# A change to a kernel

A Trainium2 kernel in raw Bass. Each change is traced through the code before it is run; then its result is given, and at the end why.

## The inputs

The reference program's inputs, by name, type and shape:

~~~text
x: float32 [16, 256, 256]
ctx_1024: float32 [16, 77, 256]
L0_xattn_Wq: float32 [256, 256]
L0_xattn_bq: float32 [256]
L0_xattn_Wk: float32 [256, 256]
L0_xattn_bk: float32 [256]
L0_xattn_Wv: float32 [256, 256]
L0_xattn_bv: float32 [256]
L0_xattn_Wo: float32 [256, 256]
L0_xattn_bo: float32 [256]
L0_ffn_gate_w: float32 [8, 256]
L0_ffn_lb_bias: float32 [8]
L0_ffn_w1: float32 [8, 256, 256]
L0_ffn_w2: float32 [8, 256, 256]
L0_ffn_cfc: float32 [256, 256]
L0_ffn_cproj: float32 [256, 256]
~~~

## The kernel

This version passes the check below. Parts that the changes do not touch are left out, as marked.

~~~python
from contextlib import ExitStack
import concourse.bass as bass
import numpy as np
from concourse import mybir
F32 = mybir.dt.float32
BF16 = mybir.dt.bfloat16
I32 = mybir.dt.int32
U32 = mybir.dt.uint32
ALU = mybir.AluOpType
ACT = mybir.ActivationFunctionType
AX = mybir.AxisListType
P = 128
NK = 77
NH = 16
DH = 16
D = 256
KC = D // P
T = 2
TOK = T * P
E = 8
SW = 80
# ... lines 22 to 30 left out
EXPERTS = E + 1
# ... lines 32 to 34 left out
        self.sem, self.per = sem, per
    def at(self, b, k=None):
        k = self.per if k is None else max(k, 0)
        value = (b + 1) * self.per + k
        return max(value, 0) if isinstance(value, int) else value
def xattn_moe_kernel(nc, x, ctx_in, wq, wk, wv, wo, bq, bk, bv, bo, gate_w, lb_bias, w1, w2, cfc, cproj,
                     ident_in, head_of_in, iota_in, out):
    NB = x.shape[0]
    sw_dram = nc.dram_tensor("sw_scratch", [E, TOK], F32, kind="Internal").ap()
    with ExitStack() as stack:
        def sb(name, shape, dt=F32):
            return stack.enter_context(nc.sbuf_tensor(name, shape, dt))
# ... lines 47 to 49 left out
        def sig(name, per=1):
            signals.append(Signal(stack.enter_context(nc.semaphore(name)), per))
            return signals[-1]
        def plain(name):
            return stack.enter_context(nc.semaphore(name))
        wq_sb, wk_sb, wv_sb, wo_sb = (sb(n, [P, KC, D]) for n in ("wq_sb", "wk_sb", "wv_sb", "wo_sb"))
        w1_sb = sb("w1_sb", [P, E + 1, KC, D])
        w2_sb = sb("w2_sb", [P, E + 1, KC, D])
        gate_sb = sb("gate_sb", [P, KC, E])
        bq_sb, bk_sb = sb("bq_sb", [P, KC]), sb("bk_sb", [P, KC])
        bv_sb = sb("bv_sb", [NK, D])
        bo_sb = sb("bo_sb", [P, D])
        lb_sb = sb("lb_sb", [P, E])
# ... lines 63 to 69 stand in the diff
        kT = sb("kT", [P, KC, NB, NK])
        k_diag = sb("k_diag", [P, KC, GH, NK])
        v_pad = sb("v_pad", [NK, NB, NH // 2, 3 * DH])
        ln_stats, ln_mv, ln_rstd = sb("ln_stats", [P, T, 6]), sb("ln_mv", [P, T, 2]), sb("ln_rstd", [P, T])
        ln_veps, ln_minus, ln_shift = (sb(f"ln_{n}", [P, T]) for n in ("veps", "minus", "shift"))
        xn = sb("xn", [P, T, D])
        xnT = sb("xnT", [P, KC, TOK])
        qT = sb("qT", [P, KC, TOK])
        S = sb("S", [P, 2, T, NH, NK])
        top8 = sb("top8", [P, T, NH, 8])
        top_sum, beyond = sb("top_sum", [P, T, NH]), sb("beyond", [P, T, NH])
        tau = sb("tau", [P, 2, T, NH])
        over = sb("over", [P, 2, T, NH, NK])
        attn = sb("attn", [P, T, NH, NK])
        signs = sb("signs", [P, 2, T, NH, SW], BF16)
        fold_a, fold_b = sb("fold_a", [P, T, NH, SW // 2], BF16), sb("fold_b", [P, T * NH, SW // 4], BF16)
# ... lines 86 to 93 stand in the diff
        xb = sb("xb", [P, 2, T, D])
        x1 = sb("x1", [P, 2, T, D])
        f_stats, f_mv, f_rstd = sb("f_stats", [P, T, 6]), sb("f_mv", [P, T, 2]), sb("f_rstd", [P, T])
        f_veps, f_minus, f_shift = (sb(f"f_{n}", [P, T]) for n in ("veps", "minus", "shift"))
        x1n = wv_sb
# ... lines 99 to 106 stand in the diff
        sw_all = sb("sw_all", [P, 2, E, TOK])
        ctx_sb = sw_all[0:NK].rearrange("p a e n -> p (a e n)").rearrange("p (b d) -> p b d", d=D)
        g = sb("g", [P, 2, KC, TOK])
        hid = sb("hid", [P, 2, KC, TOK])
        ctxT = hid[:, 0].rearrange("p k n -> p (k n)")[:, 0:KC * 2 * NK].rearrange("p (k n) -> p k n", k=KC)
        y = wk_sb
        s_ps = ps("s_ps", [P, SB, BANK])
        h_ps = ps("h_ps", [P, 2, KC, TOK])
        y_ps = ps("y_ps", [P, T, D])
        m_ps = ps("m_ps", [P, 2, BANK])
        w_att, w_ffn, consts, spare_step = (plain(n) for n in ("w_att_loaded", "w_ffn_loaded", "consts_set",
                                                               "spare_step"))
        x_loaded = [plain(f"x_loaded_{p}") for p in range(2)]
        ctx_loaded, more_loaded = plain("ctx_loaded"), plain("more_loaded")
        sw_stored, sw_spread, out_stored = sig("sw_stored", 16), sig("sw_spread", 16), sig("out_stored", 16)
        ctxT_done, ctxT_taken = sig("ctxT_done"), sig("ctxT_taken")
        k_done, k_taken = sig("k_done"), sig("k_taken")
        v_done, v_taken = sig("v_done"), sig("v_taken")
        xT_done, xT_taken = sig("xT_done", T), sig("xT_taken", T)
        q_done, q_taken = sig("q_done", KC), sig("q_taken", KC)
        o_done, o_taken = sig("o_done", T), sig("o_taken", T)
        count_done, count_taken = sig("count_done"), sig("count_taken")
        wo_done, x1_done = sig("wo_done", T), sig("x1_done", T)
        x1T_done, x1T_taken = sig("x1T_done", T), sig("x1T_taken", T)
        logits_done, logits_sigm = sig("logits_done"), sig("logits_sigm")
        swT_done, swT_taken = sig("swT_done"), sig("swT_taken")
        k_diag_ready = sig("k_diag_ready")
        s_front, s_done, s_taken = sig("s_front", T), sig("s_done", T), sig("s_taken", T)
        veps_ready, rstd_ready, shift_ready = sig("veps_ready", T), sig("rstd_ready"), sig("shift_ready")
        xn_ready = sig("xn_ready", T)
        ln_chain = sig("ln_chain", 2 * T)
        top_chain = sig("top_chain", 2 * T)
        guess_chain = sig("guess_chain", 4 * T)
        tau_first, tau_ready = sig("tau_first", T), sig("tau_ready", ROUNDS)
# ... lines 141 to 154 stand in the diff
            return 8 * b + 16
        def rt(r, t):
            return r * T + t + 1
        def row(ap, n):
            return ap.rearrange("(a n) -> a n", a=1).broadcast_to([n, ap.shape[0]])
        def chunked(w):
            return w.rearrange("(k p) n -> p k n", p=P)
        waits_stood = plain("waits_stood_dve")
        def stand(eng):
            eng.sem_inc(waits_stood, 1)
        block = stack.enter_context(nc.Block())
        PAIRS = NB // 2
        N_ATT_LOADS = 4 + 8
        N_CONSTS = 7
        def turns(eng, turn, first=None):
            if first is not None:
                first()
            for b in range(NB + 3):
                turn(b, b % 2, 1 - b % 2, new=b < NB, mid=1 <= b < NB + 1, late=2 <= b < NB + 2, old=b >= 3,
                     ahead=b < NB - 1)
        @block.sync
        def _(sp):
# ... lines 177 to 180 left out
            def spread_weights(f, p):
# ... lines 182 to 185 left out
                if f < 2:
                    sp.wait_ge(ctxT_done.sem, ctxT_done.at((f + 1) * PAIRS // 2 - 1))
                sp.dma_start(sw_all[:, p],
                             sw_dram.rearrange("(a e) n -> a (e n)", a=1).broadcast_to([P, E * TOK])
# ... lines 190 to 193 left out
            def turn(b, p, q, new=False, late=False, old=False):
                if new:
                    load_x(b + 2, p)
                if late:
# ... lines 198 to 200 left out
            sp.dma_start(ctx_sb[:, 0:2], ctx_in[0:2].rearrange("b k d -> k b d")).then_inc(ctx_loaded, 16)
            sp.dma_start(x_sb[:, 0], x[0].rearrange("(t p) d -> p t d", p=P)).then_inc(x_loaded[0], 16)
            for dst, src in ((wk_sb, wk), (wv_sb, wv), (wq_sb, wq), (wo_sb, wo)):
                sp.dma_start(dst[:], chunked(src)).then_inc(w_att, 16)
            sp.dma_start(ctx_sb[:, 2:], ctx_in[2:].rearrange("b k d -> k b d")).then_inc(more_loaded, 16)
            sp.dma_start(x_sb[:, 1], x[1].rearrange("(t p) d -> p t d", p=P)).then_inc(x_loaded[1], 16)
            for b in range(NB + 3):
                turn(b, b % 2, 1 - b % 2, new=b < NB - 2, late=2 <= b < NB + 2, old=b >= 3)
            sp.wait_ge(out_stored.sem, out_stored.at(NB - 1))
        @block.gpsimd
        def _(pool):
# ... lines 212 to 218 stand in the diff
            pool.dma_start(w1_sb[:, E], chunked(cfc)).then_inc(w_ffn, 16)
            pool.dma_start(w2_sb[:, 0:E], w2.rearrange("e (k p) n -> p e k n", p=P)).then_inc(w_ffn, 16)
            pool.dma_start(w2_sb[:, E], chunked(cproj)).then_inc(w_ffn, 16)
            pool.dma_start(gate_sb[:], chunked(gate_w)).then_inc(w_ffn, 16)
            pool.wait_ge(consts, N_CONSTS)
            def new_rstd(b):
                pool.wait_ge(veps_ready.sem, veps_ready.at(b))
                pool.wait_ge(xn_ready.sem, xn_ready.at(b - 1))
                pool.tensor_tensor(ln_rstd[:], ln_veps[:], neg_half_pow[:], ALU.pow).then_inc(rstd_ready.sem, 1)
                pool.wait_ge(rstd_ready.sem, rstd_ready.at(b))
                pool.tensor_tensor(ln_shift[:], ln_minus[:], ln_rstd[:], ALU.mult).then_inc(shift_ready.sem, 1)
            def new_keys(b):
                pool.wait_ge(k_taken.sem, k_taken.at(b // 2))
                pool.wait_ge(s_done.sem, s_done.at(b - 1))
                pool.tensor_tensor(k_diag[:],
                                   kT[:, :, b].rearrange("p c (o k) -> p c o k", o=1).broadcast_to([P, KC, GH, NK]),
                                   head_of[:].rearrange("p (c h o) -> p c h o", c=1, o=1).broadcast_to([P, KC, GH, NK]),
                                   ALU.mult).then_inc(k_diag_ready.sem, 1)
            def new_residual(b, p):
                pool.wait_ge(x_loaded[p], x_loads(b))
                pool.wait_ge(x1_done.sem, x1_done.at(b - 2))
                pool.tensor_tensor(xb[:, p], x_sb[:, p],
                                   bo_sb[:].rearrange("p (o d) -> p o d", o=1).broadcast_to([P, T, D]),
                                   ALU.add).then_inc(xb_ready.sem, 1)
            def minus_tau(dst, p, t):
                return pool.tensor_tensor(dst, S[:, p, t],
                                          tau[:, p, t].rearrange("p (h o) -> p h o", o=1).broadcast_to([P, NH, NK]),
                                          ALU.subtract)
            def subtract(b, p, r, t):
                if r:
                    pool.wait_ge(tau_ready.sem, tau_ready.at(b, r))
                else:
                    pool.wait_ge(top_chain.sem, top_chain.at(b, 2 * t + 2))
                    pool.wait_ge(attn_checked.sem, attn_checked.at(b - 2))
                    pool.tensor_scalar(tau[:, p, t], top_sum[:, t], -1.0, 0.125, ALU.add, ALU.mult
                                       ).then_inc(guess_chain.sem, 1)
                    pool.wait_ge(guess_chain.sem, guess_chain.at(b, 4 * t + 1))
                    pool.tensor_tensor(beyond[:, t], top8[:, t, :, 7], tau[:, p, t], ALU.subtract
                                       ).then_inc(guess_chain.sem, 1)
                    pool.wait_ge(guess_chain.sem, guess_chain.at(b, 4 * t + 2))
                    pool.tensor_scalar(beyond[:, t], beyond[:, t], 0.0, 3.0 ** 0.5, ALU.max, ALU.mult
                                       ).then_inc(guess_chain.sem, 1)
                    pool.wait_ge(guess_chain.sem, guess_chain.at(b, 4 * t + 3))
                    pool.tensor_tensor(beyond[:, t], beyond[:, t], beyond[:, t], ALU.mult).then_inc(guess_chain.sem, 1)
                    pool.wait_ge(guess_chain.sem, guess_chain.at(b, 4 * t + 4))
                    pool.tensor_tensor(tau[:, p, t], tau[:, p, t], beyond[:, t], ALU.add).then_inc(tau_first.sem, 1)
                    pool.wait_ge(tau_first.sem, tau_first.at(b, t + 1))
                minus_tau(over[:, p, t], p, t).then_inc(over_ready.sem, 1)
            def mid_subtract(m, p, t):
                pool.wait_ge(tau_ready.sem, tau_ready.at(m))
# ... lines 269 to 278 stand in the diff
                pool.tensor_tensor(f_rstd[:], f_veps[:], neg_half_pow[:], ALU.pow).then_inc(f_rstd_ready.sem, 1)
# ... lines 280 to 285 stand in the diff
                                   half_pow[:], ALU.pow).then_inc(sw_ready.sem, 1)
            def turn(b, p, q, new=False, mid=False, late=False, old=False, ahead=True):
                if new:
                    new_keys(b)
                if mid:
                    for t in range(T):
                        subtract(b - 1, q, 2, t)
                if new and ahead:
                    new_rstd(b + 1)
                if mid:
                    for t in range(T):
                        subtract(b - 1, q, 3, t)
                if new:
                    for t in range(T):
                        subtract(b, p, 0, t)
                if mid:
                    for t in range(T):
                        mid_subtract(b - 1, q, t)
                    mid_tolerance(b - 1, q)
                if late:
# ... lines 306 to 313 stand in the diff
        @block.scalar
        def _(act):
            for dst, src in ((ident, ident_in), (head_of, head_of_in), (iota, iota_in),
                             (bq_sb, bq), (bk_sb, bk)):
                act.dma_start(dst[:], src).then_inc(w_att, 16)
            act.dma_start(bv_sb[:], row(bv, NK)).then_inc(w_att, 16)
            act.dma_start(bo_sb[:], row(bo, P)).then_inc(w_att, 16)
            act.dma_start(lb_sb[:], row(lb_bias, P)).then_inc(w_att, 16)
            act.wait_ge(w_att, 16 * N_ATT_LOADS)
            act.activation(sigm[:, 0, :], iota[:], ACT.Sigmoid)
            def pair(bank):
# ... lines 325 to 337 left out
            def pair_context(i):
                act.wait_ge(ctxT_done.sem, ctxT_done.at(i))
                act.wait_ge(v_done.sem, v_done.at(i - 1))
                act.activation(ctxT, h_ps[:, 0].rearrange("p c n -> p (c n)")[:, 0:KC * 2 * NK].rearrange(
                    "p (k n) -> p k n", k=KC), ACT.Copy).then_inc(ctxT_taken.sem, 1)
            def pair_keys(i):
                act.wait_ge(k_done.sem, k_done.at(i))
                for c in range(KC):
                    last = act.activation(kT[:, c, 2 * i:2 * i + 2, :],
                                          h_ps[:, 1, c, 0:2 * NK].rearrange("p (b n) -> p b n", b=2),
# ... lines 348 to 359 left out
            def new_scores(b, p, t):
                act.wait_ge(s_done.sem, s_done.at(b, t + 1))
                act.wait_ge(attn_checked.sem, attn_checked.at(b - 2))
                flat = S[:, p, t].rearrange("p h k -> p (h k)")
                act.activation(flat[:, 0:12 * NK].rearrange("p (a n) -> p a n", a=2), s_ps[:, 0:2, 0:6 * NK],
                               ACT.Copy, scale=DH ** -0.5)
                act.activation(flat[:, 12 * NK:], s_ps[:, 2, 0:4 * NK], ACT.Copy, scale=DH ** -0.5
                               ).then_inc(s_taken.sem, 1)
            def sign_relu(b, p, r, t):
                act.wait_ge(over_ready.sem, over_ready.at(b, rt(r, t)))
                if r < COUNTS:
                    if r:
                        act.wait_ge(signs_folded.sem, signs_folded.at(b, rt(r - 1, t)))
                    else:
                        act.wait_ge(signs_folded.sem, signs_folded.at(b - 2))
                    act.activation(signs[:, p, t, :, 0:NK], over[:, p, t], ACT.Sign).then_inc(sign_done.sem, 1)
                    act.wait_ge(sign_done.sem, sign_done.at(b, rt(r, t)))
# ... lines 377 to 383 stand in the diff
                    act.wait_ge(aT_done.sem, aT_done.at(m, n + 1))
                    act.wait_ge(o_done.sem, o_done.at(m, t))
                    act.activation(attnT[:, 4 * i:4 * i + 4, :],
                                   s_ps[0:NK, n % SB, :].rearrange("p (h n) -> p h n", h=4),
                                   ACT.Copy).then_inc(aT_taken.sem, 1)
                act.wait_ge(o_done.sem, o_done.at(m, t + 1))
                act.wait_ge(wo_done.sem, wo_done.at(m - 1))
                act.activation(OT[:, :, t * P:(t + 1) * P], pair(t), ACT.Copy).then_inc(o_taken.sem, 1)
            def late_turned(m, p):
                act.wait_ge(l1_done.sem, l1_done.at(m - 2))
                for t in range(T):
                    act.wait_ge(x1T_done.sem, x1T_done.at(m, t + 1))
                    act.activation(x1nT[:, p, :, t * P:(t + 1) * P], pair(t), ACT.Copy).then_inc(x1T_taken.sem, 1)
            def late_sigmoids(m):
                act.wait_ge(logits_done.sem, logits_done.at(m))
                act.wait_ge(w_ready.sem, w_ready.at(m - 1))
                act.activation(sigm[:].rearrange("p t e -> p (t e)"), m_ps[:, 0, 0:T * E],
                               ACT.Sigmoid).then_inc(logits_sigm.sem, 1)
            def late_roots(f):
                act.wait_ge(swT_done.sem, swT_done.at(f))
                act.wait_ge(sw_stored.sem, sw_stored.at(f - 1))
                act.activation(swT[:], m_ps[0:E, 1, 0:TOK], ACT.Copy).then_inc(swT_taken.sem, 1)
            def old_shared(f):
                act.wait_ge(l1_done.sem, l1_done.at(f, 1))
                act.activation(g[:, 0], h_ps[:, 0], ACT.Relu).then_inc(gated.sem, 1)
# ... lines 409 to 412 left out
            def turn(b, p, q, new=False, mid=False, late=False, old=False, ahead=True):
# ... lines 414 to 418 left out
                def keys_on(i):
                    if b < 2:
                        i += PAIRS // 2 * b
                        pair_keys(i)
                        if i < PAIRS - 1:
# ... lines 424 to 427 left out
                if new:
                    new_turned(b, 0)
                square(0)
                if new:
# ... lines 432 to 434 left out
                if mid:
                    sign_relu(b - 1, q, 2, 0)
                    sign_relu(b - 1, q, 2, 1)
                if new:
                    new_scores(b, p, 0)
                square(2)
                if new:
# ... lines 442 to 446 left out
                if late:
                    late_product(b - 2, 0)
                square(3)
                if mid:
                    sign_relu(b - 1, q, 3, 0)
                    sign_relu(b - 1, q, 3, 1)
                if late:
                    late_product(b - 2, 1)
                square(4)
                if new:
# ... lines 457 to 461 left out
                if late:
                    late_norm(b - 2, p)
                if late:
                    late_turned(b - 2, p)
                if mid:
                    mid_attention(b - 1, 0)
                square(6)
                if late:
                    late_sigmoids(b - 2)
                if mid:
                    mid_attention(b - 1, 1)
                square(7)
                if new and ahead:
                    new_norm(b + 1, q)
                keys_on(3)
                if new:
                    sign_relu(b, p, 1, 0)
                square(8)
                if new:
                    sign_relu(b, p, 1, 1)
                if late:
# ... lines 483 to 485 left out
        def _(pe):
            pe.wait_ge(w_att, 16 * N_ATT_LOADS)
            pe.wait_ge(consts, N_CONSTS)
            def late_roots(f):
                pe.wait_ge(sw_ready.sem, sw_ready.at(f))
                pe.wait_ge(x1T_taken.sem, x1T_taken.at(f))
                for t in range(T):
                    last = pe.transpose(m_ps[0:E, 1, t * P:(t + 1) * P], sw[:, t, :], ident[:])
                last.then_inc(swT_done.sem, 1)
            def pair_context(i):
# ... lines 496 to 501 left out
                for k in range(KC):
                    for j in range(2):
                        last = pe.transpose(turned[:, (2 * k + j) * NK:(2 * k + j + 1) * NK],
                                            ctx_sb[:, 2 * i + j, k * P:(k + 1) * P], ident[0:NK, 0:NK])
                last.then_inc(ctxT_done.sem, 1)
            def pair_keys(i):
                pe.wait_ge(ctxT_taken.sem, ctxT_taken.at(i))
                pe.wait_ge(k_taken.sem, k_taken.at(i - 1))
                for c in range(KC):
                    for k in range(KC):
                        last = pe.matmul(h_ps[:, 1, c, 0:2 * NK], wk_sb[:, k, c * P:(c + 1) * P],
                                         ctxT[:, k, :], start=(k == 0), stop=(k == KC - 1))
                last.then_inc(k_done.sem, 1)
            def pair_values(i):
                pe.wait_ge(v_taken.sem, v_taken.at(i - 1))
                for j in range(2):
                    for k in range(KC):
                        last = pe.matmul(y_ps[0:NK, j, :], ctxT[:, k, j * NK:(j + 1) * NK], wv_sb[:, k, :],
                                         start=(k == 0), stop=(k == KC - 1))
                last.then_inc(v_done.sem, 1)
            def new_turned(b, t):
# ... lines 523 to 525 left out
                else:
                    pe.wait_ge(gate_chain.sem, gate_chain.at(b - 3, 1))
# ... lines 528 to 537 left out
            def new_scores(b, t):
# ... lines 539 to 542 left out
                else:
                    pe.wait_ge(aT_taken.sem, aT_taken.at(b - 3))
                for c, r, h0, n, bank, col in ((0, 0, 0, 4, 0, 0), (0, 1, 0, 4, 1, 0), (1, 0, 0, 4, 2, 0),
                                               (1, 1, 2, 2, 0, 4), (1, 1, 0, 2, 1, 4)):
                    rows = slice(r * HALF, (r + 1) * HALF)
                    if (c, bank) == (1, 0):
                        pe.wait_ge(s_front.sem, s_front.at(b, t + 1))
                    last = pe.matmul(s_ps[:, bank, col * NK:(col + n) * NK], qT[rows, c, t * P:(t + 1) * P],
                                     k_diag[rows, c, h0:h0 + n, :].rearrange("p h k -> p (h k)"),
                                     start=True, stop=True)
                    if (c, bank) == (0, 0):
                        last.then_inc(s_front.sem, 1)
# ... lines 555 to 563 stand in the diff
                if new:
                    pe.wait_ge(s_taken.sem, s_taken.at(m + 2))
                else:
                    pe.wait_ge(gate_chain.sem, gate_chain.at(m - 1, 1))
                for i in range(4):
                    n = 4 * t + i
                    pe.wait_ge(aT_taken.sem, aT_taken.at(m, n - SB + 1))
                    for j in range(4):
                        last = pe.transpose(s_ps[0:NK, n % SB, j * P:(j + 1) * P], attn[:, t, 4 * i + j, :], ident[:])
                    last.then_inc(aT_done.sem, 1)
                for i in range(4):
                    pe.wait_ge(aT_taken.sem, aT_taken.at(m, 4 * t + i + 1))
                    for j in (0, 2, 1, 3):
# ... lines 577 to 579 left out
                        last = pe.matmul(m_ps[32 * quad:32 * quad + 32, t, c * P:(c + 1) * P], v_pad[:, m, h // 2, (h % 2) * DH:(h % 2 + 2) * DH],
# ... lines 581 to 595 left out
            def late_route(m, p):
                pe.wait_ge(w_ffn, 16 * 5)
                pe.wait_ge(x1T_taken.sem, x1T_taken.at(m))
                for t in range(T):
                    for k in range(KC):
                        last = pe.matmul(m_ps[:, 0, t * E:(t + 1) * E], x1nT[:, p, k, t * P:(t + 1) * P],
# ... lines 602 to 613 left out
            def layer2(f, i, late):
                e = ORDER[i]
                pe.wait_ge(hid_ready.sem, hid_ready.at(f, i + 1))
                if i == 0:
                    pe.wait_ge(y_ready.sem, y_ready.at(f - 1))
                    if late:
                        pe.wait_ge(count_taken.sem, count_taken.at(f + 1))
                for t in range(T):
                    for c in range(KC):
                        last = pe.matmul(y_ps[:, t, :], hid[:, i % 2, c, t * P:(t + 1) * P], w2_sb[:, e, c, :],
# ... lines 624 to 626 left out
            def turn(b, p, q, new=False, mid=False, late=False, old=False, ahead=True):
# ... lines 628 to 630 left out
                def l2(i):
                    if old:
                        layer2(b - 3, i, late)
# ... lines 634 to 637 left out
                if late:
                    late_unsettled(b - 2)
                if new:
                    new_turned(b, 0)
                l1(1)
                if new:
                    new_turned(b, 1)
                l2(0)
                if new:
                    new_queries(b)
                l1(2)
                if new:
# ... lines 650 to 652 left out
                if new:
                    new_scores(b, 1)
                if b < 2:
                    for i in range(PAIRS // 2 * b, PAIRS // 2 * (b + 1)):
# ... lines 657 to 659 left out
                        if i < PAIRS - 1:
                            pair_context(i + 1)
                l2(2)
                if late:
                    late_product(b - 2, 0, new)
# ... lines 665 to 667 left out
                if late:
                    late_product(b - 2, 1, new)
                if late:
# ... lines 671 to 674 left out
                if late:
                    late_turned(b - 2)
                l1(7)
                if late:
                    late_route(b - 2, p)
                l2(6)
                l1(8)
                l2(7)
                l2(8)
                if late:
                    late_roots(b - 2)
# ... lines 686 to 693 stand in the diff
            def norm_stats(b, t, src, stats, mv, minus, veps, chain, ready):
                dve.bn_stats(stats[:, t], src).then_inc(chain.sem, 1)
                dve.wait_ge(chain.sem, chain.at(b, 2 * t + 1))
                dve.bn_aggr(mv[:, t], stats[:, t]).then_inc(chain.sem, 1)
                dve.wait_ge(chain.sem, chain.at(b, 2 * t + 2))
                dve.tensor_scalar(minus[:, t:t + 1], mv[:, t, 0:1], -1.0, None, ALU.mult)
                dve.tensor_scalar(veps[:, t:t + 1], mv[:, t, 1:2], LN_EPS, None, ALU.add).then_inc(ready.sem, 1)
            def new_stats(b, p):
                dve.wait_ge(x_loaded[p], x_loads(b))
                dve.wait_ge(shift_ready.sem, shift_ready.at(b - 1))
                for t in range(T):
                    norm_stats(b, t, x_sb[:, p, t], ln_stats, ln_mv, ln_minus, ln_veps, ln_chain, veps_ready)
            def pair_values(i):
                dve.wait_ge(v_done.sem, v_done.at(i))
                for j in range(2):
                    dst = v_pad[:, 2 * i + j].rearrange("p a (u d) -> p a u d", u=3)
                    last = dve.tensor_tensor(dst[:, :, 0:3:2, :],
                                             y_ps[0:NK, j, :].rearrange("p (a u d) -> p a u d", u=2, d=DH),
                                             bv_sb[:].rearrange("p (a u d) -> p a u d", u=2, d=DH), ALU.add)
                last.then_inc(v_taken.sem, 1)
            def new_tau(b, p, t):
                dve.wait_ge(s_taken.sem, s_taken.at(b, t + 1))
                for h in range(NH):
# ... lines 717 to 719 left out
                dve.tensor_reduce(top_sum[:, t], top8[:, t], AX.X, ALU.add).then_inc(top_chain.sem, 1)
            def newton(b, p, r, between, gap=None):
                n0 = 4 * r
                if r == COUNTS:
                    for t in range(T):
                        dve.wait_ge(relu_done.sem, relu_done.at(b, rt(r, t)))
                        dve.tensor_reduce(fsum[:, t * NH:(t + 1) * NH], over[:, p, t], AX.X, ALU.add
# ... lines 727 to 729 left out
                    dve.scalar_tensor_tensor(step[:], fsum[:], -1.0, rden[:], ALU.add, ALU.mult
                                             ).then_inc(newton_chain.sem, 1)
                    dve.wait_ge(newton_chain.sem, newton_chain.at(b))
                    dve.scalar_tensor_tensor(flat(tau[:, p]), step[:], 2.0, flat(tau[:, p]), ALU.mult, ALU.add
                                             ).then_inc(tau_ready.sem, 1)
                    return
                for t in range(T):
                    dve.wait_ge(sign_done.sem, sign_done.at(b, rt(r, t)))
                    dve.tensor_tensor(fold_a[:, t], signs[:, p, t, :, 0:SW // 2], signs[:, p, t, :, SW // 2:], ALU.add
                                      ).then_inc(signs_folded.sem, 1)
                    dve.wait_ge(relu_done.sem, relu_done.at(b, rt(r, t)))
                    dve.tensor_reduce(fsum[:, t * NH:(t + 1) * NH], over[:, p, t], AX.X, ALU.add
# ... lines 742 to 746 left out
                dve.tensor_tensor(fold_b[:], halves[:, :, 0:SW // 4], halves[:, :, SW // 4:], ALU.add
# ... lines 748 to 750 left out
                dve.tensor_reduce(den[:, p], fold_b[:], AX.X, ALU.add).then_inc(newton_chain.sem, 1)
                dve.wait_ge(newton_chain.sem, newton_chain.at(b, n0 + 2))
                dve.reciprocal(rden[:], den[:, p]).then_inc(newton_chain.sem, 1)
                dve.wait_ge(newton_chain.sem, newton_chain.at(b, n0 + 3))
                dve.scalar_tensor_tensor(step[:], fsum[:], -1.0, rden[:], ALU.add, ALU.mult
                                         ).then_inc(newton_chain.sem, 1)
                dve.wait_ge(newton_chain.sem, newton_chain.at(b, n0 + 4))
                dve.scalar_tensor_tensor(flat(tau[:, p]), step[:], 2.0, flat(tau[:, p]), ALU.mult, ALU.add
                                         ).then_inc(tau_ready.sem, 1)
            def flat(ap):
                return ap.rearrange("p t h -> p (t h)")
# ... lines 762 to 779 stand in the diff
            def late_settle(m, p):
                dve.wait_ge(count_taken.sem, count_taken.at(m))
                stand(dve)
                count = dve.value_load(unsettled_count[0:1, 0:1], min_val=0, max_val=P * T * NH)
                with dve.If(count > 0):
                    spare_steps(p)
                dve.engine_nop().then_inc(attn_checked.sem, 1)
            def spare_steps(p):
                all_s, all_r = (a.rearrange("p t h k -> p (t h) k") for a in (S[:, p], attn[:]))
                tau_m = flat(tau[:, p])
                tau_row = tau_m.rearrange("p (h o) -> p h o", o=1).broadcast_to([P, T * NH, NK])
                K = 9
                with dve.Fori(0, SPARE) as s:
                    dve.tensor_tensor(all_r, all_s, tau_row, ALU.subtract).then_inc(spare_step, 1)
# ... lines 794 to 796 left out
                    dve.tensor_reduce(spare_f[:], all_r, AX.X, ALU.add).then_inc(spare_step, 1)
                    dve.wait_ge(spare_step, s * K + 3)
                    dve.tensor_tensor(all_r, all_s, tau_row, ALU.is_gt).then_inc(spare_step, 1)
                    dve.wait_ge(spare_step, s * K + 4)
                    dve.tensor_reduce(spare_n[:], all_r, AX.X, ALU.add).then_inc(spare_step, 1)
# ... lines 802 to 804 left out
                    dve.reciprocal(spare_r[:], spare_n[:]).then_inc(spare_step, 1)
                    dve.wait_ge(spare_step, s * K + 7)
                    dve.scalar_tensor_tensor(spare_f[:], spare_f[:], -1.0, spare_r[:], ALU.add, ALU.mult
                                             ).then_inc(spare_step, 1)
                    dve.wait_ge(spare_step, s * K + 8)
                    dve.tensor_tensor(tau_m, tau_m, spare_f[:], ALU.add).then_inc(spare_step, 1)
                    dve.wait_ge(spare_step, s * K + 9)
                    stand(dve)
                dve.tensor_tensor(all_r, all_s, tau_row, ALU.subtract).then_inc(spare_step, 1)
# ... lines 814 to 817 left out
            def late_stats(m, p):
                dve.wait_ge(f_shift_ready.sem, f_shift_ready.at(m - 1))
                dve.wait_ge(xb_ready.sem, xb_ready.at(m))
                for t in range(T):
                    dve.wait_ge(wo_done.sem, wo_done.at(m, t + 1))
                    dve.tensor_tensor(x1[:, p, t], m_ps[:, t, 0:D], xb[:, p, t], ALU.add).then_inc(x1_done.sem, 1)
                for t in range(T):
                    dve.wait_ge(x1_done.sem, x1_done.at(m, t + 1))
                    norm_stats(m, t, x1[:, p, t], f_stats, f_mv, f_minus, f_veps, f_chain, f_veps_ready)
            def late_gate(m):
                dve.wait_ge(logits_sigm.sem, logits_sigm.at(m))
                dve.tensor_tensor(biased[:], m_ps[:, 0, 0:T * E].rearrange("p (t e) -> p t e", t=T),
                                  lb_sb[:].rearrange("p (o e) -> p o e", o=1).broadcast_to([P, T, E]),
                                  ALU.add).then_inc(gate_chain.sem, 1)
                dve.wait_ge(gate_chain.sem, gate_chain.at(m, 1))
                for t in range(T):
# ... lines 834 to 867 stand in the diff
                    dve.wait_ge(sw_spread.sem, sw_spread.at(f))
                    dve.wait_ge(gated.sem, gated.at(f, 1))
                dve.wait_ge(l1_done.sem, l1_done.at(f, i + 1))
                dve.wait_ge(hid_ready.sem, hid_ready.at(f, i - 1))
                dve.scalar_tensor_tensor(g[:, i % 2], h_ps[:, i % 2], 0.0,
                                         sw_all[:, p, e:e + 1, :].broadcast_to([P, KC, TOK]),
                                         ALU.max, ALU.mult).then_inc(gated.sem, 1)
            def old_finish(f, p):
                dve.wait_ge(l2_done.sem, l2_done.at(f))
                dve.wait_ge(out_stored.sem, out_stored.at(f - 1))
                for t in range(T):
                    dve.tensor_tensor(y[:, t], y_ps[:, t, :], x1[:, p, t], ALU.add).then_inc(y_ready.sem, 1)
            def turn(b, p, q, new=False, mid=False, late=False, old=False, ahead=True):
# ... lines 881 to 888 left out
                def values(i):
                    if b < 2:
                        pair_values(PAIRS // 2 * b + i)
                def verdict():
                    if late:
                        late_verdict(b - 2)
                if mid:
# ... lines 896 to 899 left out
                if new and ahead:
                    new_stats(b + 1, q)
                if late:
                    late_settle(b - 2, p)
                newton_and_gates(mid, b - 1, q, 2, 2)
                if new:
                    new_tau(b, p, 0)
                gates(3)
                if new:
                    new_tau(b, p, 1)
                values(0)
                newton_and_gates(mid, b - 1, q, 3, 4)
                if mid:
                    mid_magnitude(b - 1, q)
                if late:
                    late_stats(b - 2, p)
                gates(5)
# ... lines 917 to 928 stand in the diff
def kernel(**inputs):
    import concourse.bacc as bacc
    from concourse.bass_utils import run_bass_kernel_spmd
    a = {k.replace("L0_xattn_", "").replace("L0_ffn_", ""): np.ascontiguousarray(v) for k, v in inputs.items()}
    def turned(w):
        return np.ascontiguousarray(np.swapaxes(w, -1, -2))
    arrays = {
        "x": a["x"], "ctx": a["ctx_1024"], "wq": a["Wq"], "wk": a["Wk"], "wv": a["Wv"], "wo": a["Wo"],
        "bq": turned(a["bq"].reshape(KC, P)), "bk": turned(a["bk"].reshape(KC, P)), "bv": a["bv"], "bo": a["bo"],
        "gate_w": turned(a["gate_w"]), "lb_bias": a["lb_bias"], "w1": turned(a["w1"]), "w2": turned(a["w2"]),
        "cfc": turned(a["cfc"]), "cproj": turned(a["cproj"]),
        "ident": np.eye(P, dtype=np.float32),
        "head_of": np.tile(np.repeat(np.eye(GH, dtype=np.float32), DH, axis=0), (2, 1)),
        "iota": np.tile(np.arange(E, dtype=np.float32), (P, 1)),
# ... lines 943 to 950 left out
~~~

## The check

Each version is built for the chip and then run in the instruction-level simulator with its race detector on. The run must end, and the outputs must be finite and agree with the reference within bounds. A version can fail by a data race, a semaphore race, a deadlock, NaN or inf, wrong values, a read of memory that it has not written, or a refusal by the build. The simulator fills memory that was never written with NaN and refuses most reads of bytes that still belong to an earlier tile. The race detector takes semaphore waits and drains, with what follows from them, as order. Queue order serves between TensorE's matmuls and transposes, except in the row-tile case below; on another engine it does not order a compute instruction's write after an earlier compute instruction's read, whatever the distance. It also counts as data races, when nothing orders them, two engines on one PSUM bank and 32-partition quadrant, reads included; two matmuls from different row tiles of one tiling mode into one bank and quadrant; and two Pool instructions in which different Q7 cores both read or both write the same 16 partitions, the cores being counted from each operand's start partition. A wait on an engine's compute instruction covers its earlier compute instructions. Most reads of SBUF or PSUM bytes last written under another tensor's name are refused, padding included.

## Change 1, to the kernel above

~~~diff
--- before.py
+++ after.py
@@ -63,7 +63,6 @@
         ident = sb("ident", [P, P])
         head_of = sb("head_of", [P, GH])
         iota = sb("iota", [P, E])
-        zeros = sb("zeros", [P, T, 2])
         ones = sb("ones", [P, 1])
         half_pow, neg_half_pow = sb("half_pow", [P, T * E]), sb("neg_half_pow", [P, T])
         x_sb = sb("x_sb", [P, 2, T, D])
@@ -86,8 +85,8 @@
         fsum, den = sb("fsum", [P, T * NH]), sb("den", [P, 2, T * NH])
         rden, step = sb("rden", [P, T * NH]), sb("step", [P, T * NH])
         spare_f, spare_n, spare_r = (sb(f"spare_{n}", [P, T * NH]) for n in "fnr")
-        tol, asum, unsettled = (sb(n, [P, T * NH]) for n in ("tol", "asum", "unsettled"))
-        unsettled_any = sb("unsettled_any", [P, 1])
+        tol = sb("tol", [P, T, NH])
+        asum, tol_sum, unsettled = (sb(n, [P, T]) for n in ("asum", "tol_sum", "unsettled"))
         unsettled_count = sb("unsettled_count", [1, 1], I32)
         attnT = sb("attnT", [NK, NH, P])
         OT = sb("OT", [P, KC, TOK])
@@ -99,8 +98,9 @@
         x1nT = sb("x1nT", [P, 2, KC, TOK])
         biased, best = sb("biased", [P, T, E]), sb("best", [P, T, 8])
         best_at, best_f = sb("best_at", [P, T, 8], U32), sb("best_f", [P, T, 2])
-        first, chosen = sb("first", [P, T, E]), sb("chosen", [P, T, E])
-        sigm, wsel = sb("sigm", [P, T, E]), sb("wsel", [P, T, E])
+        apart = sb("apart", [P, T, 2, E])
+        chosen = sb("chosen", [P, T, E])
+        sigm, wsel = sb("sigm", [P, T, E]), sb("wsel", [P, T, E + 1])
         wsum, wrec, wnorm = sb("wsum", [P, T]), sb("wrec", [P, T]), sb("wnorm", [P, T, E])
         sw = sb("sw", [P, T, E])
         swT = sb("swT", [E, TOK])
@@ -141,14 +141,15 @@
         over_ready, relu_done = (sig(n, ROUNDS * T) for n in ("over_ready", "relu_done"))
         sign_done = sig("sign_done", COUNTS * T)
         f_summed, signs_folded = sig("f_summed", ROUNDS * T), sig("signs_folded", COUNTS * T)
-        attn_over, attn_ready, attn_summed = (sig(n, T) for n in ("attn_over", "attn_ready", "attn_summed"))
+        attn_over, attn_ready = (sig(n, T) for n in ("attn_over", "attn_ready"))
         newton_chain = sig("newton_chain", 4 * COUNTS + 1)
-        check_chain, unsettled_known, attn_checked = sig("check_chain", 4), sig("unsettled_known"), sig("attn_checked")
+        check_chain, unsettled_known, attn_checked = sig("check_chain", 5), sig("unsettled_known"), sig("attn_checked")
         aT_done, aT_taken = sig("aT_done", 4 * T), sig("aT_taken", 4 * T)
         xb_ready = sig("xb_ready")
         f_chain, f_veps_ready = sig("f_chain", 2 * T), sig("f_veps_ready", T)
         f_rstd_ready, f_shift_ready, x1n_ready = sig("f_rstd_ready"), sig("f_shift_ready"), sig("x1n_ready", T)
-        gate_chain, w_ready, sw_ready = sig("gate_chain", 10), sig("w_ready"), sig("sw_ready")
+        gate_chain, pick_chain, w_chain = sig("gate_chain", 3), sig("pick_chain", 5), sig("w_chain", 2)
+        w_ready, sw_ready = sig("w_ready"), sig("sw_ready")
         l1_done, gated, hid_ready, l2_done = (sig(n, EXPERTS) for n in ("l1_done", "gated", "hid_ready", "l2_done"))
         y_ready = sig("y_ready", T)
         def x_loads(b):
@@ -212,7 +213,7 @@
             for s in signals:
                 pool.sem_inc(s.sem, s.per)
             pool.sem_inc(x_loaded[1], 8)
-            for t, v in ((ones, 1.0), (half_pow, 0.5), (neg_half_pow, -0.5)):
+            for t, v in ((ones, 1.0), (half_pow, 0.5), (neg_half_pow, -0.5), (wsel[:, :, E:], 1e-6)):
                 pool.memset(t[:], v).then_inc(consts, 1)
             pool.wait_ge(w_att, 16 * N_ATT_LOADS)
             pool.dma_start(w1_sb[:, 0:E], w1.rearrange("e (k p) n -> p e k n", p=P)).then_inc(w_ffn, 16)
@@ -269,10 +270,35 @@
                 pool.wait_ge(aT_done.sem, aT_done.at(m - 1))
                 minus_tau(attn[:, t], p, t).then_inc(attn_over.sem, 1)
             def mid_tolerance(m, p):
+                tol_all = tol[:].rearrange("p t h -> p (t h)")
                 pool.wait_ge(check_chain.sem, check_chain.at(m, 1))
-                pool.tensor_scalar(tol[:], tol[:], 1.0, 5e-7, ALU.max, ALU.mult).then_inc(check_chain.sem, 1)
+                pool.tensor_scalar(tol_all, tol_all, 1.0, 1.25e-7, ALU.max, ALU.mult).then_inc(check_chain.sem, 1)
                 pool.wait_ge(check_chain.sem, check_chain.at(m, 2))
-                pool.tensor_tensor(tol[:], tol[:], den[:, p], ALU.mult).then_inc(check_chain.sem, 1)
+                pool.tensor_tensor(tol_all, tol_all, den[:, p], ALU.mult).then_inc(check_chain.sem, 1)
+            def mid_verdict(m):
+                pool.wait_ge(attn_ready.sem, attn_ready.at(m))
+                pool.wait_ge(check_chain.sem, check_chain.at(m, 4))
+                pool.wait_ge(count_done.sem, count_done.at(m - 1))
+                pool.tensor_tensor(unsettled[:], asum[:], tol_sum[:], ALU.subtract).then_inc(check_chain.sem, 1)
+                pool.wait_ge(check_chain.sem, check_chain.at(m, 5))
+                pool.tensor_scalar(unsettled[:], unsettled[:], -float(NH), 0.0, ALU.add, ALU.is_gt
+                                   ).then_inc(unsettled_known.sem, 1)
+            def late_pick(m):
+                pool.wait_ge(gate_chain.sem, gate_chain.at(m))
+                pool.tensor_copy(best_f[:], best_at[:, :, 0:2]).then_inc(pick_chain.sem, 1)
+                pool.wait_ge(pick_chain.sem, pick_chain.at(m, 1))
+                pool.tensor_tensor(apart[:],
+                                   iota[:].rearrange("p (a b e) -> p a b e", a=1, b=1).broadcast_to([P, T, 2, E]),
+                                   best_f[:].rearrange("p t (j o) -> p t j o", o=1).broadcast_to([P, T, 2, E]),
+                                   ALU.subtract).then_inc(pick_chain.sem, 1)
+                pool.wait_ge(pick_chain.sem, pick_chain.at(m, 2))
+                apart_all = apart[:].rearrange("p t j e -> p (t j e)")
+                pool.tensor_scalar(apart_all, apart_all, 0.0, None, ALU.is_equal).then_inc(pick_chain.sem, 1)
+                pool.wait_ge(pick_chain.sem, pick_chain.at(m, 3))
+                pool.tensor_tensor(chosen[:], apart[:, :, 0], apart[:, :, 1], ALU.add).then_inc(pick_chain.sem, 1)
+                pool.wait_ge(pick_chain.sem, pick_chain.at(m, 4))
+                pool.wait_ge(logits_sigm.sem, logits_sigm.at(m))
+                pool.tensor_tensor(wsel[:, :, 0:E], sigm[:], chosen[:], ALU.mult).then_inc(pick_chain.sem, 1)
             def late_rstd(m):
                 pool.wait_ge(f_veps_ready.sem, f_veps_ready.at(m))
                 pool.wait_ge(x1n_ready.sem, x1n_ready.at(m - 1))
@@ -280,6 +306,10 @@
                 pool.wait_ge(f_rstd_ready.sem, f_rstd_ready.at(m))
                 pool.tensor_tensor(f_shift[:], f_minus[:], f_rstd[:], ALU.mult).then_inc(f_shift_ready.sem, 1)
             def late_weight_roots(m):
+                pool.wait_ge(w_chain.sem, w_chain.at(m))
+                pool.tensor_tensor(wnorm[:], wsel[:, :, 0:E],
+                                   wrec[:].rearrange("p (t o) -> p t o", o=1).broadcast_to([P, T, E]),
+                                   ALU.mult).then_inc(w_ready.sem, 1)
                 pool.wait_ge(w_ready.sem, w_ready.at(m))
                 pool.wait_ge(swT_done.sem, swT_done.at(m - 1))
                 pool.tensor_tensor(sw[:].rearrange("p t e -> p (t e)"), wnorm[:].rearrange("p t e -> p (t e)"),
@@ -306,8 +336,13 @@
                     late_rstd(b - 2)
                 if new:
                     new_residual(b, p)
-                    for t in range(T):
-                        subtract(b, p, 1, t)
+                    subtract(b, p, 1, 0)
+                if late:
+                    late_pick(b - 2)
+                if new:
+                    subtract(b, p, 1, 1)
+                if mid:
+                    mid_verdict(b - 1)
                 if late:
                     late_weight_roots(b - 2)
             turns(pool, turn, lambda: new_rstd(0))
@@ -377,7 +412,9 @@
                 act.activation(over[:, p, t], over[:, p, t], ACT.Relu).then_inc(relu_done.sem, 1)
             def mid_attention(m, t):
                 act.wait_ge(attn_over.sem, attn_over.at(m, t + 1))
-                act.activation(attn[:, t], attn[:, t], ACT.Relu).then_inc(attn_ready.sem, 1)
+                act.wait_ge(unsettled_known.sem, unsettled_known.at(m - 1))
+                act.activation(attn[:, t], attn[:, t], ACT.Relu, accum_out=asum[:, t:t + 1]
+                               ).then_inc(attn_ready.sem, 1)
             def late_product(m, t):
                 for i in range(4):
                     n = 4 * t + i
@@ -555,9 +592,12 @@
                 last.then_inc(s_done.sem, 1)
             def late_unsettled(m):
                 pe.wait_ge(unsettled_known.sem, unsettled_known.at(m))
+                pe.wait_ge(v_taken.sem, v_taken.at(PAIRS - 1))
                 pe.wait_ge(y_ready.sem, y_ready.at(m - 2))
-                pe.matmul(y_ps[0:1, 0, 0:1], unsettled_any[:], ones[:], start=True, stop=True
-                          ).then_inc(count_done.sem, 1)
+                for t in range(T):
+                    last = pe.matmul(y_ps[0:1, 0, 0:1], unsettled[:, t:t + 1], ones[:], start=(t == 0),
+                                     stop=(t == T - 1))
+                last.then_inc(count_done.sem, 1)
             def late_product(m, t, new):
                 pe.wait_ge(v_taken.sem, v_taken.at(m // 2))
                 pe.wait_ge(attn_checked.sem, attn_checked.at(m))
@@ -686,8 +726,7 @@
             turns(pe, turn)
         @block.vector
         def _(dve):
-            for t, v in ((v_pad, 0.0), (signs[:, :, :, :, NK:SW - 1], 26.0), (signs[:, :, :, :, SW - 1:], 25.0),
-                         (zeros, 0.0)):
+            for t, v in ((v_pad, 0.0), (signs[:, :, :, :, NK:SW - 1], 26.0), (signs[:, :, :, :, SW - 1:], 25.0)):
                 dve.memset(t[:], v).then_inc(consts, 1)
             dve.wait_ge(w_att, 16 * N_ATT_LOADS)
             dve.wait_ge(consts, N_CONSTS)
@@ -762,18 +801,13 @@
             def mid_magnitude(m, p):
                 tau_m = flat(tau[:, p])
                 dve.wait_ge(tau_ready.sem, tau_ready.at(m))
-                dve.scalar_tensor_tensor(tol[:], tau_m, -1.0, tau_m, ALU.mult, ALU.max).then_inc(check_chain.sem, 1)
-            def mid_check(m):
-                for t in range(T):
-                    dve.wait_ge(attn_ready.sem, attn_ready.at(m, t + 1))
-                    dve.tensor_reduce(asum[:, t * NH:(t + 1) * NH], attn[:, t], AX.X, ALU.add
-                                      ).then_inc(attn_summed.sem, 1)
+                dve.wait_ge(check_chain.sem, check_chain.at(m - 1))
+                dve.scalar_tensor_tensor(flat(tol[:]), tau_m, -1.0, tau_m, ALU.mult, ALU.max
+                                         ).then_inc(check_chain.sem, 1)
+            def mid_tolerance_sum(m):
                 dve.wait_ge(check_chain.sem, check_chain.at(m, 3))
-                dve.wait_ge(attn_summed.sem, attn_summed.at(m))
-                dve.scalar_tensor_tensor(unsettled[:], asum[:], -1.0, tol[:], ALU.add, ALU.is_gt
-                                         ).then_inc(check_chain.sem, 1)
-                dve.wait_ge(check_chain.sem, check_chain.at(m, 4))
-                dve.tensor_reduce(unsettled_any[:], unsettled[:], AX.X, ALU.add).then_inc(unsettled_known.sem, 1)
+                dve.wait_ge(unsettled_known.sem, unsettled_known.at(m - 1))
+                dve.tensor_reduce(tol_sum[:], tol[:], AX.X, ALU.add).then_inc(check_chain.sem, 1)
             def late_verdict(m):
                 dve.wait_ge(count_done.sem, count_done.at(m))
                 dve.tensor_copy(unsettled_count[:], y_ps[0:1, 0, 0:1]).then_inc(count_taken.sem, 1)
@@ -834,34 +868,16 @@
                     last = dve.max(best[:, t], biased[:, t])
                 last.then_inc(gate_chain.sem, 1)
                 dve.wait_ge(gate_chain.sem, gate_chain.at(m, 2))
+                dve.wait_ge(pick_chain.sem, pick_chain.at(m - 1, 1))
                 for t in range(T):
                     last = dve.max_index(best_at[:, t], best[:, t], biased[:, t])
                 last.then_inc(gate_chain.sem, 1)
-                dve.wait_ge(gate_chain.sem, gate_chain.at(m, 3))
-                dve.scalar_tensor_tensor(best_f[:], best_at[:, :, 0:2], 0.0, zeros[:], ALU.add, ALU.add
-                                         ).then_inc(gate_chain.sem, 1)
-                dve.wait_ge(gate_chain.sem, gate_chain.at(m, 4))
-                for t in range(T):
-                    last = dve.tensor_scalar(first[:, t], iota[:], best_f[:, t, 0:1], None, ALU.is_equal)
-                last.then_inc(gate_chain.sem, 1)
-                dve.wait_ge(gate_chain.sem, gate_chain.at(m, 5))
-                for t in range(T):
-                    last = dve.scalar_tensor_tensor(chosen[:, t], iota[:], best_f[:, t, 1:2], first[:, t],
-                                                    ALU.is_equal, ALU.add)
-                last.then_inc(gate_chain.sem, 1)
-                dve.wait_ge(gate_chain.sem, gate_chain.at(m, 6))
-                dve.tensor_tensor(wsel[:], sigm[:], chosen[:], ALU.mult).then_inc(gate_chain.sem, 1)
-                dve.wait_ge(gate_chain.sem, gate_chain.at(m, 7))
-                dve.tensor_reduce(wsum[:], wsel[:], AX.X, ALU.add).then_inc(gate_chain.sem, 1)
-                dve.wait_ge(gate_chain.sem, gate_chain.at(m, 8))
-                dve.tensor_scalar(wsum[:], wsum[:], 1e-6, None, ALU.add).then_inc(gate_chain.sem, 1)
-                dve.wait_ge(gate_chain.sem, gate_chain.at(m, 9))
-                dve.reciprocal(wrec[:], wsum[:]).then_inc(gate_chain.sem, 1)
-                dve.wait_ge(gate_chain.sem, gate_chain.at(m, 10))
-                dve.wait_ge(sw_ready.sem, sw_ready.at(m - 1))
-                dve.tensor_tensor(wnorm[:], wsel[:],
-                                  wrec[:].rearrange("p (t o) -> p t o", o=1).broadcast_to([P, T, E]),
-                                  ALU.mult).then_inc(w_ready.sem, 1)
+            def late_weights(m):
+                dve.wait_ge(pick_chain.sem, pick_chain.at(m))
+                dve.tensor_reduce(wsum[:], wsel[:], AX.X, ALU.add).then_inc(w_chain.sem, 1)
+                dve.wait_ge(w_chain.sem, w_chain.at(m, 1))
+                dve.wait_ge(w_ready.sem, w_ready.at(m - 1))
+                dve.reciprocal(wrec[:], wsum[:]).then_inc(w_chain.sem, 1)
             def old_gates(f, p, i):
                 e = ORDER[i]
                 if i == 1:
@@ -917,12 +933,14 @@
                 newton_and_gates(new, b, p, 0, 6, lambda: values(1))
                 values(2)
                 gates(7)
+                if mid:
+                    mid_tolerance_sum(b - 1)
                 if late:
                     late_gate(b - 2)
                 values(3)
+                if late:
+                    late_weights(b - 2)
                 gates(8)
-                if mid:
-                    mid_check(b - 1)
                 if old:
                     old_finish(b - 3, q)
             turns(dve, turn, lambda: new_stats(0, 0))
~~~

### Trace

1. The diff, hunk by hunk.
- `zeros` goes.
- `tol` becomes [P,T,NH]; `asum`, `tol_sum` and `unsettled` are [P,T]; `unsettled_any` goes.
- `first` goes, `apart` [P,T,2,E] comes, and `wsel` gains column E.
- Signals: `attn_summed` goes; `check_chain` per 5, `gate_chain` per 3, new `pick_chain` per 5 and `w_chain` per 2.
- Pool constants: a memset of `wsel[:, :, E:]` to 1e-6.
- Pool gains `mid_verdict`, `late_pick` and the `wnorm` product; its turn splits `subtract(b, p, 1, t)`.
- ACT: `mid_attention` gets `accum_out` and a wait.
- PE: `late_unsettled` becomes two accumulating matmuls into `y_ps[0:1, 0, 0:1]`, with a `v_taken` wait.
- DVE loses one memset, `mid_check` and most of `late_gate`; it gains `mid_tolerance_sum` and `late_weights`.

2. Constants. Does `consts` still reach `N_CONSTS = 7`? Pool now gives 4 (`ones`, `half_pow`, `neg_half_pow`, the `wsel` column), DVE 3 (`v_pad` and two `signs` pieces). The sum is 7, and DVE passes `dve.wait_ge(consts, N_CONSTS)` before reducing `wsel`, so column E is written and ordered. Later writes reach only `wsel[:, :, 0:E]`. Two tiles' worth of names disappear and no printed line still uses them. The SBUF total shrinks.

3. `check_chain`, with `at(b,k) = (b+1)*5 + k`. For m=0 the preset is 5. `mid_magnitude` waits `at(-1)` = 5 and makes 6; Pool waits 6, makes 7, waits 7, makes 8; `mid_tolerance_sum` waits 8, makes 9; `mid_verdict` waits 9, makes 10, and waits 10. For m=1 `mid_magnitude` waits 10. Each increment follows the previous one, though two engines share the semaphore, so no wait can be met by a different one. That also orders the overwriting of `tol` behind the previous `tol_sum` read.

4. Verdict buffers. `asum` is written by ACT after `unsettled_known.at(m - 1)`, which Pool's second verdict instruction raises after its first has read `asum`. `tol_sum` waits on the same signal. `unsettled` is rewritten after `count_done.at(m - 1)`, raised by the last of PE's matmuls. The in-place step waits `check_chain.at(m, 5)`. PE waits `unsettled_known.at(m)`. All three buffers are closed in both directions, and all are written before being read.

5. `accum_out=asum[:, t:t + 1]`. The Trainium skill, on activation tables, says the accumulator output adds the fp32 results along the free dim. The input is [P,NH,NK], so a row should give the sum of 16 heads, near 16, and `-float(NH)` with `is_gt` 0 fits that. Whether an old destination value would be added in is not stated; the fp32 destination and [P,1] shape are legal. A verdict of "unsettled" given in error only runs `spare_steps`, which refines `tau` and `attn`.

6. Does the looser test change values? Formerly each head was compared with 5e-7·max(|tau|,1)·den; now the row total is compared with the sum of 1.25e-7 terms over 16 heads. In the worst case one head holds the whole excess, 16·1.25e-7 = 2e-6 times a mean den, about four times before. That is still near fp32 rounding. The count is at most 256, inside `max_val=P * T * NH`.

7. `attn` with `mid_check` gone. DVE formerly saw `attn_ready` itself. Are `spare_steps` and the transposes still ordered after ACT's Relu? Pool waits `attn_ready.at(m)`, then `unsettled_known`, PE `count_done`, DVE `count_taken`, then `attn_checked`, then PE `late_product`. The chain holds. Pool's next `mid_subtract` waits `aT_done.at(m - 1)`.

8. `y_ps` bank. The PSUM page says a start clears the written bits of the whole bank on the quadrant, so no other group may be open. At b=2 the last context values could still be read: `v_taken.at(PAIRS - 1)` closes that, and those pairs were issued at b<2 on PE and DVE. The previous layer-2 result is read before `y_ready.at(m - 2)`. `layer2` of the same turn comes later on PE and waits `count_taken.at(f + 1)`. Count m=1 follows `attn_checked` of m=0, hence its `count_taken`. The second matmul has start False onto the element the first has just set, so it adds.

9. `late_pick` hazards. Queue order does not serve on Pool, so each rewrite needs a wait.
- `best_f` (m): waits `gate_chain.at(m)`; DVE had waited `pick_chain.at(m - 1)` in full in `late_weights(m-1)`, so the old read is over.
- `apart`, `chosen`, `wsel`: each waits on the previous `pick_chain` step, which is a Pool instruction covering earlier ones, including the `wnorm` read of `wsel` at m-1. DVE's old read of `wsel` precedes `w_chain.at(m - 1)`, which Pool waited.
- `best_at`: DVE waits `pick_chain.at(m - 1, 1)`.
- `sigm`: ACT rewrites after `w_ready.at(m - 1)`, now a Pool increment behind the read.

10. `wnorm` lost the wait `sw_ready.at(m - 1)`. Does Pool's write race with its own old `pow` read? Before it Pool waited `pick_chain.at(m, 1)` to `(m, 4)`, on its own instructions later than that `pow`, and `w_chain.at(m)` follows the whole pick. Ordered. `wrec` waits `w_ready.at(m - 1)`; `wsum` (m) follows `pick_chain.at(m)`, which is behind Pool's wait on `w_chain` of m-1. `biased` and `best` (m) follow `logits_sigm.at(m)`, hence `w_ready` of m-1.

11. Legality. The `apart` subtraction has three free dims with broadcasts, as `k_diag` has. All Pool operands sit in SBUF and start at partition 0, so cores keep to their own 16 partitions and PSUM is not touched. `best_at` to `best_f` is a uint32 to fp32 copy of indices 0 to 7, exact; the difference is zero exactly at the chosen expert. The sum over `wsel` of 9 columns equals the old sum plus 1e-6.

12. Deadlock, a middle turn b=5. Pool: subtract(5,1,0), late_pick(3), subtract(5,1,1), mid_verdict(4), late_weight_roots(3). `late_pick(3)` needs DVE's `late_gate(3)`, behind `newton` round 0 of 5, gates(7) and `mid_tolerance_sum(4)`. Those need `over_ready` round 0, `mid_tolerance` (earlier on Pool) and `l1(7)`, which stands before `late_route` on PE. `late_sigmoids(3)` on ACT precedes `mid_attention(4, 1)` and both precede `sign_relu(5, p, 1, 0)`.

13. Could ACT's `square(8)` close a cycle? It sits between the two `sign_relu` calls of round 1 and needs gates(8), behind `late_weights(3)`, which needs `late_pick(3)`. Pool reaches that after subtract(5,1,0), whose `tau_ready` came from DVE earlier. ACT's second `sign_relu` needs subtract(5,1,1), after the pick. No cycle. `mid_verdict(4)` needs `count_done(3)`, early in PE's turn 5. At b=NB and NB+1 the skipped `new` parts remove waits, and `late_product` waits `gate_chain.at(m - 1, 1)` in place of `s_taken`, which DVE raises in its turn b-1. At b=1 `mid_verdict(0)` meets the preset `count_done`.

14. Weighing. Nothing found breaks order, data or progress. The riskiest new access is Pool's rewrite of `wnorm` without `sw_ready`, closed by `pool.wait_ge(pick_chain.sem, pick_chain.at(m, 1))` and its successors; next is the `accum_out` behaviour. Some neighbouring lines are left out, among them part of DVE's turn and of `spare_steps`. The forecast is a pass.

Verdict before the run: it passes the check (chance of passing: 86 in 100).

### Result

The version passed the check. It also gave the right result on a Trainium2 chip.

## Why change 1 passed

A near version failed with a data race:

~~~text
PsumBankConflict: PSUM bank conflict (core 0): PE WRITE(y_ps) and the earlier DVE READ(y_ps) both use PSUM bank 5, partitions 0-31, and nothing orders them: the earlier instruction is DVE instruction #153 and engine PE is only synchronized with DVE instructions through #151.
Prior Instruction I-8075 : DVE TensorTensor out=[dt.float32@v_pad_set+5760:[[6144, 77], [48, 8], [32, 2], [1, 16]]] in=[dt.float32@y_ps_set+256:[[512, 77], [1, 256]], dt.float32@bv_sb_set:[[256, 77], [1, 256]]] op=AluOpType.add  update:S[v_taken]++1
[cut]
~~~

From that version to this one:

~~~diff
--- before.py
+++ after.py
@@ -593,4 +593,5 @@
             def late_unsettled(m):
                 pe.wait_ge(unsettled_known.sem, unsettled_known.at(m))
+                pe.wait_ge(v_taken.sem, v_taken.at(PAIRS - 1))
                 pe.wait_ge(y_ready.sem, y_ready.at(m - 2))
                 for t in range(T):
~~~

The count's matmul writes `y_ps[0:1, 0, 0:1]`, in the bank where DVE's `pair_values` still reads context values. Before the change, DVE raised `unsettled_known` in `mid_check`, which stood after `values(3)` in the DVE turn. PE's wait on it therefore covered that read.

Now Pool raises `unsettled_known` in `mid_verdict`. Pool knows DVE's progress here through `check_chain`, whose last DVE increment comes from `mid_tolerance_sum`, placed before `values(3)`. So in turn 1 nothing in that chain covers the last pair. `pe.wait_ge(v_taken.sem, v_taken.at(PAIRS - 1))` in `late_unsettled` does.

The near version differs only by that line. Its message names DVE instruction #153, which reads `y_ps_set+256` (j = 1) and updates `v_taken`, against PE's write to `y_ps` in bank 5, partitions 0-31; PE was synchronized only through #151. The destination `v_pad+5760` is 15·384 in a row of 6144 = 16·384, so it is context 15, the second of the last pair (PAIRS = 8).

The deciding rule comes from the check, and the PSUM page agrees: two engines on one bank and quadrant need an order, reads included and columns regardless. The passing version also ran right on the chip; the near version's chip run is not run.

The trace in hindsight. The forecast was right. Step 8 decided it: it quotes the `v_taken` wait as what protects the last context values, though it does not say that moving `unsettled_known` to Pool removed the old cover. Step 14 ranked `wnorm` as riskiest; the near run failed at `y_ps`.

Step 2, "Two tiles' worth of names disappear": three do, `zeros`, `unsettled_any` and `first`. Step 6, "In the worst case one head holds the whole excess": heads below 1 can offset further excess, so a factor of four is no bound.

Step 13's account of `square(8)` and `gates(8)` rests on left-out lines. The pass settles the step 5 doubt only as far as values within bounds.

To carry over. When the increment of a semaphore moves to another engine, list every earlier access of the old engine that its wait covered, PSUM reads of unrelated data in the same bank included, and check that the new chain still reaches past each one.
